# Gated cross-attention, layer norm and top-1 routed ternary-weight expert layers

A Trainium2 kernel in raw Bass, and a series of changes to it. Each change is traced through the code, then its result is given.

The kernel runs 64 blocks of 128 queries through 16-head attention over 77 context keys, adds a residual, normalises, routes each token to one expert and applies ternary expert weights. PE holds masked scores in PSUM banks 0 and 1, shifted key-pair scores in banks 2 to 5, transposes and key projections in bank 6, and weighted values, projection, logits and ranks in bank 7. VectorE takes maxima, normalises and adds residuals; ScalarE computes exponentials and copies PSUM to SBUF; GPSIMD expands keys, splits the maxima into three BF16 parts and scatters rows. The block loops of the engines are software-pipelined, and every hand-over is a counting semaphore such as `nm_split`, `nmT_psum`, `moving_ready`, `shifted`, `exp_done` or `proj_done`. Sorted token rows go to DRAM and come back in tiles for the expert phase.

## The inputs

The reference program's inputs, by name, type and shape:

~~~text
x: float32 [64, 128, 128]
ctx_1024: float32 [64, 77, 128]
mask_1x1xSxS2_ik0: int32 [1, 1, 128, 77]
g_xattn: float32 [1]
g_ffn: float32 [1]
L0_xattn_Wq: float32 [8, 8]
L0_xattn_Wk: float32 [8, 8]
L0_xattn_Wv: float32 [8, 8]
L0_xattn_Wo: float32 [128, 128]
L0_xattn_bo: float32 [128]
L0_ffn_shared_w1: float32 [256, 128]
L0_ffn_shared_w2: float32 [128, 256]
L0_ffn_expert_w1: float32 [8, 256, 128]
L0_ffn_expert_w2: float32 [8, 128, 256]
L0_ffn_router_w: float32 [8, 128]
L0_ffn_ln_gamma: float32 [128]
L0_ffn_ln_beta: float32 [128]
~~~

## The kernel

This version passes the check below. Parts that the changes do not touch are left out, as marked.

~~~python
import numpy as np
import concourse.bass as bass
from concourse import mybir
from contextlib import ExitStack
FP32 = mybir.dt.float32
BF16 = mybir.dt.bfloat16
I32 = mybir.dt.int32
FP32R = mybir.dt.float32r
ALU = mybir.AluOpType
ACT = mybir.ActivationFunctionType
AX = mybir.AxisListType
P = 128
B, SQ, D = 64, 128, 128
SK = 77
H = 16
HD = D // H
GH = 4
G = H // GH
GR = P // G
GK = GH * SK
SP = SK + 1
CH = 3
CR = GH * SP // CH
PIECES = 6
QB = 4
NQ = B // QB
XC = 8
QUANT = 14
E, F = 8, 256
FB = F // P
NE = E + 1
EPS = 1e-5
TOKENS = B * SQ
REGION = TOKENS + P
ROW = D + 4
NT = -(-(TOKENS // P + E - 1) // 12) * 12
LG = 384
RK = LG + 4 * 8
TOT = RK + 4 * 8
PARTS = 3
MR = P - SK
PAYS = 4
SLOTS = 6
NG = NT // 2 // SLOTS
MASKED = -1e20
BANK = 512
def ge(eng, sem, value):
    if not isinstance(value, int) or value > 0:
        eng.wait_ge(sem, value)
def build(nc, A):
    ctx = ExitStack()
    with ctx:
        def sb(name, shape, dt=FP32):
            return ctx.enter_context(nc.sbuf_tensor(name, shape, dt))
        def sem(name):
            return ctx.enter_context(nc.semaphore(name))
        PS = ctx.enter_context(nc.psum_tensor("PS", [P, 8, BANK], FP32))
        X = sb("X", [P, B, ROW])
# ... lines 59 to 79 left out
        MT = sb("MT", [P, P])
        WVO = sb("WVO", [P, D])
# ... lines 82 to 92 left out
        nhalf = sb("nhalf", [P, NE, FB])
        wabs2 = sb("wabs2", [P, NE])
        half2 = sb("half2", [P, NE])
        nhalf2 = sb("nhalf2", [P, NE])
        rw = sb("rw", [E, D])
        carrier = sb("carrier", [P, 1])
        RWT = sb("RWT", [P, E])
        st = sb("st", [P, B, 6])
        mv = sb("mv", [P, B, 2])
        ve = sb("ve", [P, B])
        sd = sb("sd", [P, B])
        rstd = sb("rstd", [P, B])
        nmr = sb("nmr", [P, B])
        xn = sb("xn", [P, QB, D])
        hx = sb("hx", [P, QB, D])
        bo_part = sb("bo_part", [P, 3, D], BF16)
        bo_rest = sb("bo_rest", [P, D])
        bo3 = sb("bo3", [P, D], BF16)
        xT = sb("xT", [P, 2, QB * P])
        ctxp = sb("ctxp", [SK, QB, D])
        ctxT = sb("ctxT", [P, QB * SK])
        kp = sb("kp", [P, QB, SK])
        kbd = sb("kbd", [P, 2, QB, GH, SP])
        vm = sb("vm", [CR, 2, CH, G, GR])
# ... lines 117 to 120 left out
        PT = shared[0:CR, :].rearrange("p (s g c) -> p s g c", s=2, g=G)
# ... lines 122 to 176 left out
        ctx_in = [sem("ctx_in0"), sem("ctx_in1")]
        ctx_zeroed = sem("ctx_zeroed")
        pool_c, dve_c = sem("pool_step"), sem("dve_step")
        consts_ready, var_ready, sd_ready, stats_ready = (sem(x) for x in ("consts_ready", "var_ready", "sd_ready", "stats_ready"))
        tanh_ready, bd_ready, wo_psum, wo_copied = (sem(x) for x in ("tanh_ready", "bd_ready", "wo_psum", "wo_copied"))
        wvo_psum, quantised, wT_psum, wT_copied = (sem(x) for x in ("wvo_psum", "quantised", "wT_psum", "wT_copied"))
        bo_ready, top_ready, gexp_ready = (sem(x) for x in ("bo_ready", "top_ready", "gexp_ready"))
        xn_ready, vm_ready = sem("xn_ready"), sem("vm_ready")
        xT_psum, xT_copied = sem("xT_psum"), sem("xT_copied")
        ctxT_psum, ctxT_copied, ctxp_in = sem("ctxT_psum"), sem("ctxT_copied"), sem("ctxp_in")
        kp_psum, kp_copied, kbd_ready = sem("kp_psum"), sem("kp_copied"), sem("kbd_ready")
        maskpad_ready = sem("maskpad_ready")
        maskT_psum, maskT_copied = sem("maskT_psum"), sem("maskT_copied")
        scores_ready, max_ready = sem("scores_ready"), sem("max_ready")
        split_step, nm_split = sem("split_step"), sem("nm_split")
        nmT_psum, moving_ready = sem("nmT_psum"), sem("moving_ready")
        shifted, exp_done = sem("shifted"), sem("exp_done")
        pv_done, o_ready, proj_done, x1_done = sem("pv_done"), sem("o_ready"), sem("proj_done"), sem("x1_done")
        x1_stats, rinv_done = sem("x1_stats"), sem("rinv_done")
        h_ready, hT_psum, hT_copied, logits_done = sem("h_ready"), sem("hT_psum"), sem("hT_copied"), sem("logits_done")
        aggregated, logits_kept = sem("aggregated"), sem("logits_kept")
        root_step = sem("root_step")
        eq_ready, ranks_psum, pos_ready, tables_ready = (sem(x) for x in ("eq_ready", "ranks_psum", "pos_ready", "tables_ready"))
        rw_psum, rw_copied = sem("rw_psum"), sem("rw_copied")
        thresholds_ready, w2_scaled = sem("thresholds_ready"), sem("w2_scaled")
        sorted_out = [sem(f"sorted_out{k}") for k in range(PAYS)]
        pads_out, carried = sem("pads_out"), sem("carried")
        tile_in = [sem(f"tile_in{k}") for k in range(SLOTS)]
        xh_ready, tileT_psum, tileT_copied, h_part, split_done = (sem(x) for x in ("xh_ready", "tileT_psum", "tileT_copied", "h_part", "split_done"))
# ... lines 206 to 208 left out
        N_W = 8
        FIRST = B // XC
        @block.sync
        def _(sp):
            def load_x(c):
                n = B // XC
                sp.dma_start(X[:, c * n:(c + 1) * n, 0:D],
                             A["x"][c * n:(c + 1) * n].rearrange("b q d -> q b d")).then_inc(x_in[c], 16)
# ... lines 217 to 227 left out
            def load_ctxp(q):
                ge(sp, ctxT_psum, q)
                sp.dma_start(ctxp[:], A["ctx"][q * QB:(q + 1) * QB].rearrange("b k d -> k b d")).then_inc(ctxp_in, 16)
# ... lines 231 to 256 left out
            sp.wait_ge(pads_out, 16 * NE)
            def group(g, first=False):
                for k in range(SLOTS):
                    if not first:
                        sp.wait_ge(out_done[k], 32 * g)
                    for a in range(2):
                        row = sp.value_load(tile_row[0:1, bass.ds((g * SLOTS + k) * 2 + a, 1)], min_val=0, max_val=E * REGION)
                        sp.dma_start(tin[:, k, a, :], A["rows"][bass.ds(row, P), :]).then_inc(tile_in[k], 16)
# ... lines 265 to 270 left out
        def _(pool):
            n = [0]
            def step(ins):
                n[0] += 1
                ins.then_inc(pool_c, 1)
                pool.wait_ge(pool_c, n[0])
            def band(t, pattern, base_lo, base_hi, cm):
                step(nc.gpsimd.affine_select(out=t, in_=t, compare_op=ALU.is_ge, fill=0.0, base=base_lo,
                                             pattern=pattern, channel_multiplier=cm))
                step(nc.gpsimd.affine_select(out=t, in_=t, compare_op=ALU.is_ge, fill=0.0, base=base_hi,
                                             pattern=[[-s, c] for s, c in pattern], channel_multiplier=-cm))
            step(nc.gpsimd.memset(ident[:], 0.0))
            step(nc.gpsimd.affine_select(out=ident[:], in_=ident[:], compare_op=ALU.not_equal, fill=1.0,
                                         base=0, pattern=[[-1, P]], channel_multiplier=1))
            step(nc.gpsimd.memset(headsel[:], 1.0))
            band(headsel[:], [[-HD, H], [0, HD]], 0, HD - 1, 1)
            step(nc.gpsimd.memset(onesb[:], 1.0))
            step(nc.gpsimd.tensor_copy(identb[:], ident[:]))
            step(nc.gpsimd.memset(maskpad[:], 0.0))
            pool.sem_inc(masks_early, 1)
            step(nc.gpsimd.memset(ctxq[:], 0.0))
            pool.sem_inc(ctx_zeroed, 1)
            step(nc.gpsimd.memset(kbd[:], 0.0))
            step(nc.gpsimd.tensor_tensor(rowsel[:], headsel[:, 0:GH, 0], headsel[:, GH:2 * GH, 0], ALU.add))
            for g in (2, 3):
                step(nc.gpsimd.tensor_tensor(rowsel[:], rowsel[:], headsel[:, g * GH:(g + 1) * GH, 0], ALU.add))
# ... lines 297 to 302 left out
            def expand_keys(b):
                q, j = b // QB, b % QB
                pool.wait_ge(kp_copied, q + 1)
                ge(pool, shifted, 2 * (b - 2 * QB) + 2)
                nc.gpsimd.tensor_tensor(kbd[:, q % 2, j, :, 0:SK], kp[:, j].unsqueeze(1).broadcast_to([P, GH, SK]),
                                        rowsel[:].unsqueeze(2).broadcast_to([P, GH, SK]), ALU.mult).then_inc(kbd_ready, 1)
# ... lines 309 to 318 left out
            def build_lists():
                step(nc.gpsimd.affine_select(out=trib[:], in_=onesb[:], compare_op=ALU.is_ge, fill=0.0, base=-1,
                                             pattern=[[1, P]], channel_multiplier=-1))
                for i in range(E):
                    step(nc.gpsimd.memset(rank[:, i:i + 1], float(E - i)))
                for i in range(NE):
                    step(nc.gpsimd.memset(region0[:, i:i + 1], float(i * REGION)))
                step(nc.gpsimd.iota(num_i[:], pattern=[[1, NT]], base=0, channel_multiplier=0))
                step(nc.gpsimd.tensor_copy(num[:], num_i[:]))
                step(nc.gpsimd.iota(tok_i[:], pattern=[[SQ, B]], base=0, channel_multiplier=1))
                step(nc.gpsimd.tensor_copy(X[:, :, D + 3:ROW].bitcast(I32), tok_i[:].unsqueeze(2)))
                step(nc.gpsimd.memset(padding[:], 0.0))
                step(nc.gpsimd.memset(padding[:, ROW - 1:ROW].bitcast(I32), TOKENS))
                pool.sem_inc(lists_ready, 1)
            def two_heads(t, chunk, group_):
                return bass.AP(t.tensor, t.offset, [list(t.ap[0]), [chunk + HD, CH], [group_, G], [1, 2 * HD]])
            def make_vm(b):
                q, j = b // QB, b % QB
                if j == 0:
                    pool.wait_ge(ctx_in[q % 2], 16 * PIECES * (q // 2 + 1))
                ge(pool, pv_done, b - 1)
                nc.gpsimd.tensor_tensor(two_heads(vm[:, b % 2], P, GR), two_heads(ctxq[:, q % 2, j], D, GR),
                                        two_heads(own[:], GR, 0), ALU.mult).then_inc(vm_ready, 1)
            def split_max(b):
                pool.wait_ge(max_ready, 2 * b + 2)
                ge(pool, nmT_psum, b)
                nc.gpsimd.tensor_copy(nm3[:, 0:H], nm[:, b % 2]).then_inc(split_step, 1)
                pool.wait_ge(split_step, 3 * b + 1)
                nc.gpsimd.tensor_tensor(nm_rest[:], nm[:, b % 2], nm3[:, 0:H], ALU.subtract).then_inc(split_step, 1)
                pool.wait_ge(split_step, 3 * b + 2)
                nc.gpsimd.tensor_copy(nm3[:, H:2 * H], nm_rest[:]).then_inc(split_step, 1)
                pool.wait_ge(split_step, 3 * b + 3)
                nc.gpsimd.tensor_tensor(nm3[:, 2 * H:3 * H], nm_rest[:], nm3[:, H:2 * H], ALU.subtract).then_inc(nm_split, 1)
            def root(q, part_):
                of = slice(q * QB, (q + 1) * QB)
                if part_ == 0:
                    pool.wait_ge(aggregated, QB * (q + 1))
                for k, (to, in0, in1, op) in enumerate((
                        (veq[:], mv[:, of, 1], var_scale[:], ALU.mult), (veq[:], veq[:], var_add[:], ALU.add),
# ... lines 358 to 361 left out
                    if (k >= 4) == part_:
                        nc.gpsimd.tensor_tensor(to, in0, in1, op).then_inc(root_step, 1)
                        pool.wait_ge(root_step, 10 * q + k + 1)
            def row_of(idx):
                return bass.IndirectOffsetOnAxis(ap=idx.bitcast(mybir.dt.uint32), axis=0)
            def store_rows(b):
                pool.wait_ge(pos_ready, b // QB + 1)
                nc.gpsimd.indirect_dma_start(out=A["rows"][:, :], out_offset=row_of(pos_i[:, b:b + 1]),
                                             in_=X[:, b, :], in_offset=None).then_inc(sorted_out[b % PAYS], 16)
            for b in range(B + 3):
                q, j = b // QB, b % QB
# ... lines 373 to 377 left out
                    expand_keys(b + QB - 1)
                if j == 3 and q >= 1:
                    root(q - 1, 0)
                if q >= 4:
                    store_rows(b - 4 * QB)
                if b < B:
                    split_max(b)
                if b == 0:
                    build_lists()
            root(NQ - 1, 0)
            root(NQ - 1, 1)
            for b in range(B - 4 * QB + 3, B):
                store_rows(b)
            def carry(n):
                pool.wait_ge(carried, n + 1)
                nc.gpsimd.tensor_tensor(carrier[:], rank[:, 0:1], rank[:, 0:1], ALU.add).then_inc(carried, 1)
            nc.gpsimd.memset(carrier[:], 0.0).then_inc(carried, 1)
            def group(g):
                for k in range(SLOTS):
                    pool.wait_ge(res_ready, g * SLOTS + k + 1)
                    carry(g * SLOTS + k)
                    for a in range(2):
                        nc.gpsimd.indirect_dma_start(out=A["out"].rearrange("b q d -> (b q) d"),
                                                     out_offset=row_of(tin[:, k, a, ROW - 1:ROW]),
                                                     in_=res[:, k, a, :], in_offset=None,
                                                     bounds_check=TOKENS - 1, oob_is_err=False).then_inc(out_done[k], 16)
            with pool.Fori(0, NG) as gi:
                group(gi)
        @block.vector
        def _(dve):
            n = [0]
            def step(ins, signal=None):
                if signal is not None:
                    ins.then_inc(signal, 1)
                    dve.wait_ge(signal, 1)
                    return
                n[0] += 1
                ins.then_inc(dve_c, 1)
                dve.wait_ge(dve_c, n[0])
# ... lines 417 to 425 left out
            def add_eps(of, nth):
                nc.vector.tensor_scalar(ve[:, of], mv[:, of, 1], EPS, None, ALU.add).then_inc(var_ready, 1)
                dve.wait_ge(var_ready, nth)
            def scales(of, nth):
# ... lines 430 to 456 left out
            step(nc.vector.tensor_scalar(bo[:], bo[:], tgx[:], None, ALU.mult), bd_ready)
            dve.wait_ge(wo_psum, 1)
            step(nc.vector.tensor_copy(woT[:], PS[:, 0, 0:P]), wo_copied)
            dve.wait_ge(wvo_psum, 1)
            step(nc.vector.tensor_scalar(WVO[:], PS[:, 0, 0:D], tgx[:], None, ALU.mult))
            dve.wait_ge(rw_psum, 1)
            step(nc.vector.tensor_copy(RWT[:], PS[:, 4, 0:E]), rw_copied)
            def split_bias():
                step(nc.vector.tensor_copy(bo_part[:, 0], bo[:]))
                step(nc.vector.tensor_tensor(bo_rest[:], bo[:], bo_part[:, 0], ALU.subtract))
                step(nc.vector.tensor_copy(bo_part[:, 1], bo_rest[:]))
                step(nc.vector.tensor_tensor(bo_rest[:], bo_rest[:], bo_part[:, 1], ALU.subtract))
                step(nc.vector.tensor_copy(bo_part[:, 2], bo_rest[:]))
                step(nc.vector.tensor_scalar(bo3[:], bo_part[:, 0], ident[:, 0:1], None, ALU.mult))
                step(nc.vector.scalar_tensor_tensor(bo3[:], bo_part[:, 1], ident[:, 1:2], bo3[:], ALU.mult, ALU.add))
                step(nc.vector.scalar_tensor_tensor(bo3[:], bo_part[:, 2], ident[:, 2:3], bo3[:], ALU.mult, ALU.add), bo_ready)
            split_bias()
            def take_max(b, u):
                dve.wait_ge(scores_ready, 2 * b + u + 1)
                ge(dve, nm_split, b - 1)
                nc.vector.tensor_reduce(nm[:, b % 2, 2 * u * GH:2 * (u + 1) * GH].rearrange("p (g i) -> p g i", g=2),
                                        PS[:, 0:2, 0:GK].rearrange("p g (i k) -> p g i k", k=SK),
                                        AX.X, ALU.max, negate=True).then_inc(max_ready, 1)
            def normalise(b):
                dve.wait_ge(pv_done, b + 1)
                nc.vector.reciprocal(rinv[:], PS[:, 7, P:2 * P]).then_inc(rinv_done, 1)
                dve.wait_ge(rinv_done, b + 1)
                ge(dve, proj_done, b)
                nc.vector.tensor_tensor(oT[:], PS[:, 7, 0:P], rinv[:], ALU.mult).then_inc(o_ready, 1)
            def residual(b):
                dve.wait_ge(proj_done, b + 1)
                xb = X[:, b, 0:D]
                nc.vector.tensor_tensor(xb, xb, PS[:, 7, 2 * P:3 * P], ALU.add).then_inc(x1_done, 1)
                dve.wait_ge(x1_done, b + 1)
                nc.vector.bn_stats(st[:, bass.ds(b, 1), :].squeeze(1), xb).then_inc(x1_stats, 1)
            def aggregate(b):
                dve.wait_ge(x1_stats, b + 1)
                nc.vector.bn_aggr(mv[:, b, :], st[:, b, :]).then_inc(aggregated, 1)
            def quad_of(q):
                return slice(q * QB, (q + 1) * QB)
            shape = [P, QB, E]
            def best_logit(q, bank):
                step(nc.vector.tensor_reduce(lmax[:, quad_of(q)], PS[:, bank, LG:RK].rearrange("p (b e) -> p b e", e=E), AX.X, ALU.max))
                nc.vector.tensor_tensor(lg[:, quad_of(q)], PS[:, bank, LG:RK].rearrange("p (b e) -> p b e", e=E),
                                        lmax[:, quad_of(q)].unsqueeze(2).broadcast_to(shape), ALU.subtract).then_inc(top_ready, 1)
                dve.wait_ge(top_ready, q + 1)
            def mark_equals(q):
                step(nc.vector.tensor_tensor(eq[:], lg[:, quad_of(q)], zeroq[:].unsqueeze(2).broadcast_to(shape), ALU.is_equal))
                step(nc.vector.tensor_tensor(eq[:], eq[:], rank[:].unsqueeze(1).broadcast_to(shape), ALU.mult))
            def choose(q):
                step(nc.vector.tensor_reduce(best[:, quad_of(q)], eq[:], AX.X, ALU.max))
                nc.vector.tensor_tensor(eqb[:, quad_of(q)], eq[:], best[:, quad_of(q)].unsqueeze(2).broadcast_to(shape),
                                        ALU.is_equal).then_inc(eq_ready, 1)
            def read_ranks(q, bank):
                dve.wait_ge(ranks_psum, q + 1)
                step(nc.vector.tensor_tensor(place[:], PS[:, bank, RK:TOT].rearrange("p (b e) -> p b e", e=E),
                                             free_row[:, q % 2].unsqueeze(1).broadcast_to(shape), ALU.add))
                step(nc.vector.tensor_tensor(free_row[:, (q + 1) % 2], PS[:, bank, TOT:TOT + E], free_row[:, q % 2], ALU.add))
            def take_place(q):
                step(nc.vector.tensor_tensor(place[:], place[:], eqb[:, quad_of(q)], ALU.mult))
                step(nc.vector.tensor_reduce(pos[:, quad_of(q)], place[:], AX.X, ALU.add))
            def finish_rows(q):
                step(nc.vector.tensor_tensor(pos_i[:, quad_of(q)], pos[:, quad_of(q)], zeroq[:], ALU.add))
                dve.wait_ge(gexp_ready, q + 1)
                step(nc.vector.tensor_reduce(topp[:, quad_of(q)], gate[:], AX.X, ALU.add))
                nc.vector.reciprocal(X[:, quad_of(q), D + 2], topp[:, quad_of(q)]).then_inc(pos_ready, 1)
                dve.wait_ge(pos_ready, q + 1)
            def sum_sizes(e):
                step(nc.vector.tensor_reduce(wabs[:, e], w1n[:, e], AX.X, ALU.add, apply_absolute_value=True))
                step(nc.vector.tensor_reduce(wabs2[:, e:e + 1], w2n[:, e], AX.X, ALU.add, apply_absolute_value=True))
            def thresholds():
                step(nc.vector.tensor_scalar(wabs[:], wabs[:], 1.0 / D, 1e-5, ALU.mult, ALU.max))
                step(nc.vector.tensor_scalar(wabs2[:], wabs2[:], 1.0 / F, 1e-5, ALU.mult, ALU.max))
                for s_, hh, nh in ((wabs, half, nhalf), (wabs2, half2, nhalf2)):
                    step(nc.vector.tensor_scalar(hh[:], s_[:], 0.5, None, ALU.mult))
                    step(nc.vector.tensor_scalar(nh[:], s_[:], -0.5, None, ALU.mult))
                step(nc.vector.tensor_scalar(wabs2[:], wabs2[:], tgf[:], None, ALU.mult), thresholds_ready)
            def mark_negative(w, nh, e):
                step(nc.vector.tensor_tensor(neg[:].rearrange("p (b d) -> p b d", b=w.shape[1]), w,
                                             nh.broadcast_to(list(w.shape)), ALU.is_lt))
            def ternary_w1(e):
                for f in range(FB):
                    ins = nc.vector.scalar_tensor_tensor(w1n[:, e, f], w1n[:, e, f], half[:, e, f:f + 1], neg[:, f * D:(f + 1) * D],
                                                         ALU.is_gt, ALU.subtract)
                step(ins)
            def ternary_w2(e):
                nc.vector.scalar_tensor_tensor(w2n[:, e], w2n[:, e], half2[:, e:e + 1], neg[:],
                                               ALU.is_gt, ALU.subtract).then_inc(quantised, 1)
                dve.wait_ge(quantised, e + 1)
            def keep_wT(e):
                dve.wait_ge(wT_psum, e + 1)
                nc.vector.tensor_copy(W1T[:, e], PS[:, 2 + 2 * (e % 2), 0:F])
                nc.vector.tensor_copy(W2T[:, e], PS[:, 3 + 2 * (e % 2), 0:F]).then_inc(wT_copied, 1)
# ... lines 550 to 599 left out
            for q, bank, copies in ((NQ - 2, 7, (3, 4)), (NQ - 1, 1, (7, 8))):
                dve.wait_ge(logits_done, q - (NQ - 3))
                best_logit(q, bank)
                mark_equals(q)
# ... lines 604 to 656 left out
            def combine(g, k):
                n = g * SLOTS + k
                dve.wait_ge(y_psum, n + 1)
                y = PS[:, 4 + k % 2, :].rearrange("p (a w d) -> p a w d", a=2, w=2)
                nc.vector.tensor_tensor(res[:, k], tin[:, k, :, 0:D], y[:, :, 0], ALU.add).then_inc(y_sum, 1)
                dve.wait_ge(y_sum, n + 1)
                for a in range(2):
# ... lines 664 to 668 left out
            split(0, 0)
            def group(g, first=False, last=False):
                for k in range(SLOTS):
                    if k < SLOTS - 2:
# ... lines 673 to 689 left out
        def _(act):
# ... lines 691 to 697 left out
            act.dma_start(gf[:], A["g_f"].unsqueeze(0).broadcast_to([P, 1])).then_inc(w_in, 16)
            act.dma_start(bo[:], A["bo"].unsqueeze(0).broadcast_to([P, D])).then_inc(w_in, 16)
            act.dma_start(gamma[:], A["gamma"].unsqueeze(1)).then_inc(w_in, 16)
            act.dma_start(beta[:], A["beta"].unsqueeze(1)).then_inc(w_in, 16)
            act.dma_start(rw[:], A["rw"][:, :]).then_inc(w_in, 16)
            def roots_of(of, nth):
                act.wait_ge(var_ready, nth)
                nc.scalar.activation(sd[:, of], ve[:, of], ACT.Sqrt).then_inc(sd_ready, 1)
            roots_of(slice(0, FIRST), 1)
            def normalised(to, b):
                return nc.scalar.activation(to[:, b % QB, :], X[:, b, 0:D], ACT.Identity, bias=nmr[:, b:b + 1], scale=rstd[:, b:b + 1])
            def make_xn(q, pair):
# ... lines 710 to 715 left out
                if pair == 1:
                    ins.then_inc(xn_ready, 1)
            def make_h(q, pair):
                if pair == 0:
                    act.wait_ge(root_step, 10 * q + 10)
                    ge(act, hT_psum, q)
                for b in (QB * q + 2 * pair, QB * q + 2 * pair + 1):
                    ins = nc.scalar.activation(hx[:, b % QB, :], X[:, b, 0:D], ACT.Identity, bias=X[:, b, D + 1:D + 2], scale=X[:, b, D:D + 1])
                if pair == 1:
                    ins.then_inc(h_ready, 1)
            def copy_h(q):
                act.wait_ge(hT_psum, q + 1)
                nc.scalar.activation(hq[:], PS[:, 6, :], ACT.Identity,
                                     bias=beta[:], scale=gamma[:]).then_inc(hT_copied, 1)
            def copy_xT(q):
                act.wait_ge(xT_psum, q + 1)
                ge(act, shifted, 2 * QB * (q - 1))
                nc.scalar.copy(xT[:, q % 2], PS[:, 6, :]).then_inc(xT_copied, 1)
            def copy_ctxT(q):
                act.wait_ge(ctxT_psum, q + 1)
                nc.scalar.copy(ctxT[:], PS[:, 6, 0:QB * SK]).then_inc(ctxT_copied, 1)
            def copy_kp(q):
                act.wait_ge(kp_psum, q + 1)
                ge(act, kbd_ready, QB * q)
                nc.scalar.copy(kp[:].rearrange("p j k -> p (j k)"), PS[:, 6, 0:QB * SK]).then_inc(kp_copied, 1)
            def copy_max(b):
                act.wait_ge(nmT_psum, b + 1)
                ge(act, shifted, 2 * b)
                nc.scalar.copy(moving[0:PARTS * H, :], PS[0:PARTS * H, 6, 0:P]).then_inc(moving_ready, 1)
            def exps(b, u):
                act.wait_ge(shifted, 2 * b + 2 - u)
                ge(act, pv_done, b - 1)
                nc.scalar.activation(PT[:, b % 2, 2 * u:2 * u + 2, :], PS[0:CR, 2 + 2 * u:4 + 2 * u, 0:CH * P], ACT.Exp,
                                     scale=float(1.0 / np.sqrt(HD))).then_inc(exp_done, 1)
            copy_ctxT(0)
            copy_kp(0)
# ... lines 752 to 754 left out
            act.wait_ge(maskT_psum, 1)
            nc.scalar.copy(moving[:], PS[:, 5, 0:P]).then_inc(maskT_copied, 1)
            act.wait_ge(maskT_copied, 1)
            copy_xT(0)
# ... lines 759 to 763 left out
            def exp_logits(q):
                act.wait_ge(top_ready, q + 1)
                ge(act, pos_ready, q)
                nc.scalar.activation(gate[:], lg[:, q * QB:(q + 1) * QB], ACT.Exp).then_inc(gexp_ready, 1)
            def scale_w2(e):
                act.wait_ge(quantised, e + 1)
                nc.scalar.activation(w2n[:, e], w2n[:, e], ACT.Identity, scale=wabs2[:, e:e + 1]).then_inc(w2_scaled, 1)
            for t in range(B + 3):
                q, j = t // QB, t % QB
                if 2 <= t < B + 2:
                    exps(t - 2, 0)
                if 1 <= t < B + 1:
                    copy_max(t - 1)
                if j == 0 and q + 1 < NQ:
                    copy_kp(q + 1)
                if j == 1 and q + 1 < NQ:
# ... lines 780 to 795 left out
                    make_h(q - 2, j - 1)
                if j == 1 and q >= 3:
                    exp_logits(q - 3)
                if QUANT + 2 * NE + 1 < t <= QUANT + 3 * NE + 1:
                    scale_w2(t - QUANT - 2 * NE - 2)
            copy_h(NQ - 2)
            exp_logits(NQ - 2)
            make_h(NQ - 1, 0)
            make_h(NQ - 1, 1)
            copy_h(NQ - 1)
            exp_logits(NQ - 1)
            def copy_tileT(g, k):
                n = g * SLOTS + k
                act.wait_ge(tileT_psum, n + 1)
                ge(act, split_done, n - 1)
                nc.scalar.activation(hT[:, k % 2], PS[:, 6, 0:2 * P], ACT.Identity,
                                     bias=beta[:], scale=gamma[:]).then_inc(tileT_copied, 1)
# ... lines 813 to 828 left out
            copy_tileT(0, 0)
            def group(g, last=False):
                experts = nc.values_load_multi_w_load_instructions(
                    tile_e[0:1, bass.ds(2 * SLOTS * g, 2 * SLOTS)], engines=[mybir.EngineType.Activation], min_val=0, max_val=E - 1,
# ... lines 833 to 844 left out
        def _(pe):
            def keep_busy(n):
                for _ in range(n):
                    nc.tensor.matmul(PS[:, 3, :], onesb[:], onesb[:].unsqueeze(1).broadcast_to([P, BANK // P, P]),
                                     start=True, stop=True)
# ... lines 850 to 852 left out
            nc.tensor.matmul(PS[:, 1, 0:P], wk_bd[:].rearrange("p h d -> p (h d)"),
                             wq_bd[:].rearrange("p h d -> p (h d)"), start=True, stop=True).then_inc(MT_psum, 1)
            def transpose_x(q):
                pe.wait_ge(xn_ready, q + 1)
                for j in range(QB):
                    ins = nc.tensor.transpose(PS[:, 6, j * P:(j + 1) * P], xn[:, j, :], ident[:])
                ins.then_inc(xT_psum, 1)
            def transpose_ctx(q):
                pe.wait_ge(ctxp_in, 16 * (q + 1))
                for j in range(QB):
                    ins = nc.tensor.transpose(PS[:, 6, j * SK:(j + 1) * SK], ctxp[:, j, :], ident[0:SK, 0:SK])
                ins.then_inc(ctxT_psum, 1)
            def project_keys(q):
                pe.wait_ge(ctxT_copied, q + 1)
                nc.tensor.matmul(PS[:, 6, 0:QB * SK], MT[:], ctxT[:], start=True, stop=True).then_inc(kp_psum, 1)
            def put_mask(b, u):
                ge(pe, max_ready, 2 * b + u)
                for v in range(2):
                    nc.tensor.matmul(PS[:, v, 0:GK], identb[:], maskneg[:].rearrange("p i k -> p (i k)"),
                                     start=True, stop=False)
# ... lines 873 to 880 left out
                    r = slice(g * GR, (g + 1) * GR)
                    ins = nc.tensor.matmul(PS[:, v, 0:GK].rearrange("p (i k) -> p i k", k=SK), xT[r, q % 2, j * P:(j + 1) * P],
                                           kbd[r, q % 2, j, :, 0:SK], start=False, stop=True, tile_position=(g * GR, 0))
                ins.then_inc(scores_ready, 1)
            def transpose_max(b):
                pe.wait_ge(nm_split, b + 1)
                misc_free(b)
                nc.tensor.matmul(PS[0:PARTS * H, 6, 0:P], nm3[:], identb[:], start=True, stop=True).then_inc(nmT_psum, 1)
            def scores_of_pairs(b, u):
                q, j = b // QB, b % QB
                ge(pe, exp_done, 2 * b - u)
                for c in range(CH):
                    for g in (2 * u, 2 * u + 1):
                        r = slice(g * GR, (g + 1) * GR)
                        nc.tensor.matmul(PS[0:CR, 2 + g, c * P:(c + 1) * P],
                                         kbd[r, q % 2, j].rearrange("p i k -> p (i k)")[:, c * CR:(c + 1) * CR],
                                         xT[r, q % 2, j * P:(j + 1) * P], start=c == 0, stop=False,
                                         tile_position=(g * GR, 0), skip_group_check=True)
            def shift(b, u):
                pe.wait_ge(moving_ready, b + 1)
                if b == 0:
                    pe.wait_ge(pairs_ready, 1)
                    pe.wait_ge(maskT_copied, 1)
                for g in (2 * u, 2 * u + 1):
                    for c in range(CH):
                        ins = nc.tensor.matmul(PS[0:CR, 2 + g, c * P:(c + 1) * P],
                                               pairsel[:, g].rearrange("p i k -> p (i k)")[:, c * CR:(c + 1) * CR],
                                               moving[:], start=False, stop=c == CH - 1, skip_group_check=True)
                ins.then_inc(shifted, 1)
            def weigh(b):
                pe.wait_ge(exp_done, 2 * b + 2)
                ge(pe, o_ready, b)
                ge(pe, x1_done, b)
                for w, col in ((own[:], P), (vm[:, b % 2], 0)):
                    if col == 0:
                        pe.wait_ge(vm_ready, b + 1)
                    for c in range(CH):
                        for g in range(G):
                            ins = nc.tensor.matmul(PS[g * GR:(g + 1) * GR, 7, col:col + P], w[:, c, :] if col else w[:, c, g, :],
                                                   PT[:, b % 2, g, c * P:(c + 1) * P], start=c == 0, stop=c == CH - 1,
                                                   tile_position=(0, g * GR))
                ins.then_inc(pv_done, 1)
            def rank_rows(q, bank):
                pe.wait_ge(eq_ready, q + 1)
                of = [eqb[:, q * QB + i] for i in range(QB)]
                for i in range(QB - 1):
                    n = QB - 1 - i
                    nc.tensor.matmul(PS[:, bank, RK + (i + 1) * E:TOT].rearrange("p (b e) -> p b e", e=E), onesb[:],
                                     of[i].unsqueeze(1).broadcast_to([P, n, E]), start=i == 0, stop=False,
                                     skip_group_check=True)
                nc.tensor.matmul(PS[:, bank, RK:TOT], trib[:], eqb[:, q * QB:(q + 1) * QB].rearrange("p b e -> p (b e)"),
                                 start=False, stop=True, skip_group_check=True)
                for i in range(QB):
                    ins = nc.tensor.matmul(PS[:, bank, TOT:TOT + E], onesb[:], of[i], start=i == 0, stop=i == QB - 1,
                                           skip_group_check=True)
                return ins
            def project(b, logits_of=None, ranks_of=None):
                pe.wait_ge(o_ready, b + 1)
                ge(pe, x1_done, b)
                if b == 0:
                    pe.wait_ge(bo_ready, 1)
                nc.tensor.matmul(PS[:, 7, 2 * P:2 * P + D], oT[:], WVO[:], start=True, stop=False)
                ins = nc.tensor.matmul(PS[:, 7, 2 * P:2 * P + D], onesb[:], bo3[:], start=False, stop=True)
                if logits_of is not None:
                    ins = logits()
                if ranks_of is not None:
                    rank_rows(ranks_of, 7).then_inc(ranks_psum, 1)
                ins.then_inc(proj_done, 1)
            def transpose_h(q):
                pe.wait_ge(h_ready, q + 1)
                for j in range(QB):
                    ins = nc.tensor.transpose(PS[:, 6, j * P:(j + 1) * P], hx[:, j, :], ident[:])
                ins.then_inc(hT_psum, 1)
            def logits(bank=7):
                for j in range(QB):
                    ins = nc.tensor.matmul(PS[:, bank, LG + j * E:LG + (j + 1) * E],
                                           hq[:, j * P:(j + 1) * P], RWT[:], start=True, stop=True)
                return ins
            def misc_free(b):
                q, j = b // QB, b % QB
                if j == 0 and q + 1 < NQ:
                    pe.wait_ge(kp_copied, q + 2)
                if j == 1 and q + 1 < NQ:
                    pe.wait_ge(xT_copied, q + 2)
                if j == 2 and q + 2 < NQ:
                    pe.wait_ge(ctxT_copied, q + 3)
                if j == 3 and q >= 2:
                    pe.wait_ge(hT_copied, q - 1)
            def misc(b):
                q, j = b // QB, b % QB
                ge(pe, moving_ready, b)
                if j == 0 and q + 1 < NQ:
                    project_keys(q + 1)
                if j == 1 and q + 1 < NQ:
                    transpose_x(q + 1)
                if j == 2 and q + 2 < NQ:
                    transpose_ctx(q + 2)
                if j == 3 and q >= 2:
                    transpose_h(q - 2)
            pe.wait_ge(maskpad_ready, 1)
            nc.tensor.matmul(PS[:, 5, 0:P], maskpad[:], identb[:], start=True, stop=True).then_inc(maskT_psum, 1)
            transpose_ctx(0)
            pe.wait_ge(MT_copied, 1)
# ... lines 984 to 987 left out
            keep_busy(4)
            pe.wait_ge(bd_ready, 1)
            nc.tensor.transpose(PS[:, 0, 0:P], wo_sb[:], ident[:]).then_inc(wo_psum, 1)
            pe.wait_ge(wo_copied, 1)
            nc.tensor.matmul(PS[:, 0, 0:P], wv_bd[:].rearrange("p h d -> p (h d)"), woT[:],
                             start=True, stop=True).then_inc(wvo_psum, 1)
            nc.tensor.transpose(PS[:, 4, 0:E], rw[:], ident[0:E, 0:E]).then_inc(rw_psum, 1)
            pe.wait_ge(rw_copied, 1)
            pe.wait_ge(xT_copied, 1)
            transpose_ctx(1)
            keep_busy(2)
            pe.wait_ge(ctxT_copied, 2)
            for t in range(B + 3):
# ... lines 1001 to 1014 left out
                if t < B:
                    scores(t, 1)
                if 1 <= t < B + 1:
                    scores_of_pairs(t - 1, 0)
                if 2 <= t < B + 2:
                    weigh(t - 2)
                if 1 <= t < B + 1:
                    shift(t - 1, 0)
            def transpose_weights(e):
                if e == 0:
                    pe.wait_ge(exp_done, 2 * B)
                    pe.wait_ge(w2_scaled, NE)
                if e >= 2:
                    pe.wait_ge(wT_copied, e - 1)
                for f in range(FB):
                    nc.tensor.transpose(PS[:, 2 + 2 * (e % 2), f * P:(f + 1) * P], w1n[:, e, f, :], ident[:])
                for f in range(FB):
                    ins = nc.tensor.transpose(PS[:, 3 + 2 * (e % 2), f * P:(f + 1) * P],
                                              w2n[:, e, f * P:(f + 1) * P], ident[:])
                ins.then_inc(wT_psum, 1)
            pe.wait_ge(moving_ready, B)
            transpose_h(NQ - 2)
            for e in (0, 1, 2):
                transpose_weights(e)
            pe.wait_ge(hT_copied, NQ - 1)
            pe.wait_ge(x1_done, B)
            pe.wait_ge(top_ready, NQ - 2)
            logits(7).then_inc(logits_done, 1)
            for e in (3, 4):
                transpose_weights(e)
            rank_rows(NQ - 2, 0).then_inc(ranks_psum, 1)
            for e in (5, 6):
                transpose_weights(e)
            transpose_h(NQ - 1)
            pe.wait_ge(hT_copied, NQ)
            logits(1).then_inc(logits_done, 1)
            for e in (7, 8):
                transpose_weights(e)
            rank_rows(NQ - 1, 7).then_inc(ranks_psum, 1)
            def load_experts(first_tile, n):
                return nc.values_load_multi_w_load_instructions(
                    tile_e[0:1, bass.ds(first_tile, n)], engines=[mybir.EngineType.PE], min_val=0, max_val=E - 1,
                    skip_runtime_bounds_check_because="tile_e is a count of 0 or more, kept to E - 1 by a minimum")[1]
            def transpose_tile(g, k):
                n = g * SLOTS + k
                pe.wait_ge(xh_ready, n + 1)
                ge(pe, tileT_copied, n)
                for a in range(2):
                    ins = nc.tensor.transpose(PS[:, 6, a * P:(a + 1) * P], xh[:, k % 2, a], ident[:])
                ins.then_inc(tileT_psum, 1)
# ... lines 1065 to 1098 left out
            transpose_tile(0, 0)
            def group(g, first=False, last=False):
                experts = load_experts(0, 2 * SLOTS) if first else load_experts(2 * SLOTS * g - 4, 2 * SLOTS + 4)
                if not first:
# ... lines 1103 to 1118 left out
NAMES = {"x": "x", "ctx": "ctx_1024", "mask": "mask_1x1xSxS2_ik0", "g_x": "g_xattn", "g_f": "g_ffn",
# ... lines 1120 to 1122 left out
def kernel(**inputs):
# ... lines 1124 to 1127 left out
    for short, name in NAMES.items():
        a = np.ascontiguousarray(inputs[name])
        arrays[f"in_{short}"] = a
        args[short] = nc.dram_tensor(f"in_{short}", a.shape, mybir.dt.from_np(a.dtype), kind="ExternalInput").ap()
    args["out"] = nc.dram_tensor("out", (B, SQ, D), FP32, kind="ExternalOutput").ap()
    args["rows"] = nc.dram_tensor("rows", (E * REGION + P, ROW), FP32, kind="Internal").ap()
# ... lines 1134 to 1137 left out
~~~

## The check

Each version is built for the chip and then run in the instruction-level simulator with its race detector on. The run must end, and the outputs must be finite and agree with the reference within bounds. A version can fail by a data race (a PSUM bank conflict among them), a semaphore race, a deadlock, NaN or inf, wrong values, a read of memory that it has not written, or a refusal by the build. The simulator fills memory that was never written with NaN and refuses most reads of bytes that still belong to an earlier tile.

## Change 1, to the kernel above

This one passes the check and is taken as given; a later change starts from it.

~~~diff
--- before.py
+++ after.py
@@ -741,7 +741,7 @@
             def copy_max(b):
                 act.wait_ge(nmT_psum, b + 1)
                 ge(act, shifted, 2 * b)
-                nc.scalar.copy(moving[0:PARTS * H, :], PS[0:PARTS * H, 6, 0:P]).then_inc(moving_ready, 1)
+                nc.scalar.copy(moving[0:PARTS * H, :], PS[0:PARTS * H, 2, 0:P]).then_inc(moving_ready, 1)
             def exps(b, u):
                 act.wait_ge(shifted, 2 * b + 2 - u)
                 ge(act, pv_done, b - 1)
@@ -884,8 +884,8 @@
                 ins.then_inc(scores_ready, 1)
             def transpose_max(b):
                 pe.wait_ge(nm_split, b + 1)
-                misc_free(b)
-                nc.tensor.matmul(PS[0:PARTS * H, 6, 0:P], nm3[:], identb[:], start=True, stop=True).then_inc(nmT_psum, 1)
+                ge(pe, exp_done, 2 * b)
+                nc.tensor.matmul(PS[0:PARTS * H, 2, 0:P], nm3[:], identb[:], start=True, stop=True).then_inc(nmT_psum, 1)
             def scores_of_pairs(b, u):
                 q, j = b // QB, b % QB
                 ge(pe, exp_done, 2 * b - u)
@@ -1032,7 +1032,7 @@
                     ins = nc.tensor.transpose(PS[:, 3 + 2 * (e % 2), f * P:(f + 1) * P],
                                               w2n[:, e, f * P:(f + 1) * P], ident[:])
                 ins.then_inc(wT_psum, 1)
-            pe.wait_ge(moving_ready, B)
+            misc_free(B - 1)
             transpose_h(NQ - 2)
             for e in (0, 1, 2):
                 transpose_weights(e)
~~~

## Change 2, on top of change 1

~~~diff
--- before.py
+++ after.py
@@ -180,7 +180,7 @@
         consts_ready, var_ready, sd_ready, stats_ready = (sem(x) for x in ("consts_ready", "var_ready", "sd_ready", "stats_ready"))
         tanh_ready, bd_ready, wo_psum, wo_copied = (sem(x) for x in ("tanh_ready", "bd_ready", "wo_psum", "wo_copied"))
         wvo_psum, quantised, wT_psum, wT_copied = (sem(x) for x in ("wvo_psum", "quantised", "wT_psum", "wT_copied"))
-        bo_ready, top_ready, gexp_ready = (sem(x) for x in ("bo_ready", "top_ready", "gexp_ready"))
+        top_ready, gexp_ready = sem("top_ready"), sem("gexp_ready")
         xn_ready, vm_ready = sem("xn_ready"), sem("vm_ready")
         xT_psum, xT_copied = sem("xT_psum"), sem("xT_copied")
         ctxT_psum, ctxT_copied, ctxp_in = sem("ctxT_psum"), sem("ctxT_copied"), sem("ctxp_in")
@@ -192,6 +192,7 @@
         nmT_psum, moving_ready = sem("nmT_psum"), sem("moving_ready")
         shifted, exp_done = sem("shifted"), sem("exp_done")
         pv_done, o_ready, proj_done, x1_done = sem("pv_done"), sem("o_ready"), sem("proj_done"), sem("x1_done")
+        bias_added = sem("bias_added")
         x1_stats, rinv_done = sem("x1_stats"), sem("rinv_done")
         h_ready, hT_psum, hT_copied, logits_done = sem("h_ready"), sem("hT_psum"), sem("hT_copied"), sem("logits_done")
         aggregated, logits_kept = sem("aggregated"), sem("logits_kept")
@@ -339,6 +340,11 @@
                 ge(pool, pv_done, b - 1)
                 nc.gpsimd.tensor_tensor(two_heads(vm[:, b % 2], P, GR), two_heads(ctxq[:, q % 2, j], D, GR),
                                         two_heads(own[:], GR, 0), ALU.mult).then_inc(vm_ready, 1)
+            def add_bias(b):
+                if b == 0:
+                    pool.wait_ge(bd_ready, 1)
+                pool.wait_ge(xn_ready, b // QB + 1)
+                nc.gpsimd.tensor_tensor(X[:, b, 0:D], X[:, b, 0:D], bo[:], ALU.add).then_inc(bias_added, 1)
             def split_max(b):
                 pool.wait_ge(max_ready, 2 * b + 2)
                 ge(pool, nmT_psum, b)
@@ -381,6 +387,7 @@
                 if q >= 4:
                     store_rows(b - 4 * QB)
                 if b < B:
+                    add_bias(b)
                     split_max(b)
                 if b == 0:
                     build_lists()
@@ -461,16 +468,6 @@
             step(nc.vector.tensor_scalar(WVO[:], PS[:, 0, 0:D], tgx[:], None, ALU.mult))
             dve.wait_ge(rw_psum, 1)
             step(nc.vector.tensor_copy(RWT[:], PS[:, 4, 0:E]), rw_copied)
-            def split_bias():
-                step(nc.vector.tensor_copy(bo_part[:, 0], bo[:]))
-                step(nc.vector.tensor_tensor(bo_rest[:], bo[:], bo_part[:, 0], ALU.subtract))
-                step(nc.vector.tensor_copy(bo_part[:, 1], bo_rest[:]))
-                step(nc.vector.tensor_tensor(bo_rest[:], bo_rest[:], bo_part[:, 1], ALU.subtract))
-                step(nc.vector.tensor_copy(bo_part[:, 2], bo_rest[:]))
-                step(nc.vector.tensor_scalar(bo3[:], bo_part[:, 0], ident[:, 0:1], None, ALU.mult))
-                step(nc.vector.scalar_tensor_tensor(bo3[:], bo_part[:, 1], ident[:, 1:2], bo3[:], ALU.mult, ALU.add))
-                step(nc.vector.scalar_tensor_tensor(bo3[:], bo_part[:, 2], ident[:, 2:3], bo3[:], ALU.mult, ALU.add), bo_ready)
-            split_bias()
             def take_max(b, u):
                 dve.wait_ge(scores_ready, 2 * b + u + 1)
                 ge(dve, nm_split, b - 1)
@@ -485,6 +482,7 @@
                 nc.vector.tensor_tensor(oT[:], PS[:, 7, 0:P], rinv[:], ALU.mult).then_inc(o_ready, 1)
             def residual(b):
                 dve.wait_ge(proj_done, b + 1)
+                dve.wait_ge(bias_added, b + 1)
                 xb = X[:, b, 0:D]
                 nc.vector.tensor_tensor(xb, xb, PS[:, 7, 2 * P:3 * P], ALU.add).then_inc(x1_done, 1)
                 dve.wait_ge(x1_done, b + 1)
@@ -937,10 +935,7 @@
             def project(b, logits_of=None, ranks_of=None):
                 pe.wait_ge(o_ready, b + 1)
                 ge(pe, x1_done, b)
-                if b == 0:
-                    pe.wait_ge(bo_ready, 1)
-                nc.tensor.matmul(PS[:, 7, 2 * P:2 * P + D], oT[:], WVO[:], start=True, stop=False)
-                ins = nc.tensor.matmul(PS[:, 7, 2 * P:2 * P + D], onesb[:], bo3[:], start=False, stop=True)
+                ins = nc.tensor.matmul(PS[:, 7, 2 * P:2 * P + D], oT[:], WVO[:], start=True, stop=True)
                 if logits_of is not None:
                     ins = logits()
                 if ranks_of is not None:
@@ -968,7 +963,8 @@
                     pe.wait_ge(hT_copied, q - 1)
             def misc(b):
                 q, j = b // QB, b % QB
-                ge(pe, moving_ready, b)
+                if b > 0:
+                    misc_free(b - 1)
                 if j == 0 and q + 1 < NQ:
                     project_keys(q + 1)
                 if j == 1 and q + 1 < NQ:
~~~

The output bias is added to `X` on GPSIMD by `add_bias` instead of through the `bo3` matmul, and `misc` calls `misc_free(b - 1)` instead of waiting on `moving_ready`. Two things are to be checked: whether every read of the unbiased `X[:, b, 0:D]` precedes `add_bias(b)`, and whether `misc_free(b - 1)` orders each reuse of bank 6 with waits that can be met.

`normalised` reads `X[:, b, 0:D]` with `nmr` and `rstd`, which come from that block's statistics, so the statistics have been read by then. `xn_ready` rises once per four blocks, on the last activation of pair 1, and `add_bias(b)` waits for b // QB + 1. `bd_ready` at 1 means `bo` is final. `bias_added` rises in block order and `residual(b)` waits for b + 1, so the sum holds x, bias and projection. `transpose_x(q)` needs the same `xn_ready` count before quad q has scores, and `split_max` needs those scores anyway.

The maxima sit in bank 2, so during the block loop bank 6 serves `misc` alone. `misc_free(b - 1)` waits for the exact copy: `kp_copied` at q + 2 after `project_keys(q + 1)`, `xT_copied` at q + 2, `ctxT_copied` at q + 3, `hT_copied` at q - 1. `copy_kp(q + 1)` needs `expand_keys` up to block 4q + 3, which needs `shifted` of block 4q - 5; `copy_xT(q + 1)` needs `shifted` at 8q. Both come from earlier trips, and `copy_ctxT` and `copy_h` wait for PE's transposes alone, so the waits are met.

Verdict: it passes the check.

Result: the version passed the check.

## Change 3, on top of change 2

~~~diff
--- before.py
+++ after.py
@@ -105,9 +105,6 @@
         nmr = sb("nmr", [P, B])
         xn = sb("xn", [P, QB, D])
         hx = sb("hx", [P, QB, D])
-        bo_part = sb("bo_part", [P, 3, D], BF16)
-        bo_rest = sb("bo_rest", [P, D])
-        bo3 = sb("bo3", [P, D], BF16)
         xT = sb("xT", [P, 2, QB * P])
         ctxp = sb("ctxp", [SK, QB, D])
         ctxT = sb("ctxT", [P, QB * SK])
@@ -963,8 +960,7 @@
                     pe.wait_ge(hT_copied, q - 1)
             def misc(b):
                 q, j = b // QB, b % QB
-                if b > 0:
-                    misc_free(b - 1)
+                ge(pe, moving_ready, b)
                 if j == 0 and q + 1 < NQ:
                     project_keys(q + 1)
                 if j == 1 and q + 1 < NQ:
@@ -1028,7 +1024,7 @@
                     ins = nc.tensor.transpose(PS[:, 3 + 2 * (e % 2), f * P:(f + 1) * P],
                                               w2n[:, e, f * P:(f + 1) * P], ident[:])
                 ins.then_inc(wT_psum, 1)
-            misc_free(B - 1)
+            pe.wait_ge(moving_ready, B)
             transpose_h(NQ - 2)
             for e in (0, 1, 2):
                 transpose_weights(e)
~~~

The change deletes `bo_part`, `bo_rest` and `bo3`, and puts `moving_ready` waits in place of `misc_free` in `misc` and before `transpose_h(NQ - 2)`. Two things are to be checked: whether `moving_ready` at b implies that `misc(b - 1)`'s result has been copied out of bank 6, and whether `moving_ready` at B implies the same for `misc(B - 1)` before `transpose_h(NQ - 2)`.

The printed kernel's `transpose_max(b)` ran `misc_free(b)`, waiting for the copy of `misc(b)`, before raising `nmT_psum` to b + 1, and `copy_max(b)` waits for that count. So ACT's program has the copy of `misc(b)` ahead of `copy_max(b)`, and this version keeps ACT's order. The Trainium skill (PSUM — Partial Sum Buffer) gives ScalarE a strict FIFO queue. `moving_ready` at b, raised by `copy_max(b - 1)`, therefore implies that bank 6 holds nothing uncopied from `misc(b - 1)`. The maxima themselves use bank 2.

At the end, `misc(63)` has q = 15 and j = 3 and issues `transpose_h(13)`; its copy raises `hT_copied` to 14. By the same order that copy stands ahead of `copy_max(63)`, which raises `moving_ready` to 64 = B. `transpose_h(NQ - 2)` then finds bank 6 free.

The deleted tensors take 768, 512 and 256 bytes per partition, all multiples of 4, so later starts stay aligned. `split_bias` and the `bo3` matmul, which used them, were already gone in the version it starts from.

Verdict: it passes the check.

Result: the version passed the check.

## Change 4, to the kernel above

~~~diff
--- before.py
+++ after.py
@@ -937,10 +937,7 @@
             def project(b, logits_of=None, ranks_of=None):
                 pe.wait_ge(o_ready, b + 1)
                 ge(pe, x1_done, b)
-                if b == 0:
-                    pe.wait_ge(bo_ready, 1)
-                nc.tensor.matmul(PS[:, 7, 2 * P:2 * P + D], oT[:], WVO[:], start=True, stop=False)
-                ins = nc.tensor.matmul(PS[:, 7, 2 * P:2 * P + D], onesb[:], bo3[:], start=False, stop=True)
+                ins = nc.tensor.matmul(PS[:, 7, 2 * P:2 * P + D], oT[:], WVO[:], start=True, stop=True)
                 if logits_of is not None:
                     ins = logits()
                 if ranks_of is not None:
~~~

`project` loses the `bo3` matmul and the `bo_ready` wait, and the `WVO` matmul becomes a whole accumulation group on its own. Two things are to be checked: whether the sum that `residual` adds into `X` contains every term the reference has, `bo` included, and whether `proj_done` still signals the last write to bank 7 that its waiters read.

`onesb` is all ones, and `split_bias` puts the three BF16 parts of `bo` into rows 0, 1 and 2 of `bo3` through `ident[:, 0:1]`, `ident[:, 1:2]` and `ident[:, 2:3]`. Contracting `onesb` with `bo3` over 128 partitions gave every query row the bias, already scaled by `tgx`. Without that matmul, columns 2P to 3P of bank 7 hold only the product of `oT` and `WVO`. `residual(b)` adds those columns to `X[:, b, 0:D]`, which was loaded from `x`. The gated bias is therefore missing from all 64 × 128 rows.

`proj_done` still rises once per call, on the `WVO` matmul or on the last of `logits()`, and `residual(b)` waits for b + 1. `WVO` is also ready: VectorE finishes it in a `step` before any `normalise` raises `o_ready`. The order holds; the values do not. The incomplete sum goes on into `bn_stats`, the normalised rows, the router logits that choose each token's expert, and the residual of the output, which departs from the reference.

Verdict: it gives wrong values.

Result: the version gave wrong values.

~~~text
output 0 (64, 128, 128): relative error 5.147e-02 (under 2e-2 is asked for); farthest at (12, 92, 95): 1.0395503044128418 for 0.7075278162956238
~~~
